# Group-normalised polynomial MLP, convolution and four-direction selective scan over images

A Trainium2 kernel in Tile, and a series of changes to it. Each change is traced through the code, then its result is given.

For each image `front` normalises, upsamples, squares and downsamples the input, convolves it and leaves `xs`, `z` and `x1` in DRAM; `finish` turns the scan's result into the output. Between them `scan` walks steps, six blocks per step and four units per block: ScalarE writes decays to PSUM, GpSimd forms driving terms, VectorE runs `tensor_tensor_scan`, and TensorE sums the products. In each unit three `slot` calls advance the generators `all_work`, `front` of the next image and `finish` of the previous one. While `beating` is set, stores passed to `later` wait in `put_off` until `send` issues them on the sync queue. The framework derives the semaphores from the written order of accesses and gives each tag its slots at the first write.

## The inputs

The reference program's inputs, by name, type and shape:

~~~text
x: float32 [16, 64, 64, 96]
L0_conv_W1: float32 [384, 96]
L0_conv_b1: float32 [384]
L0_conv_W2: float32 [96, 384]
L0_conv_b2: float32 [96]
L0_conv_coef: float32 [384, 3]
L1_conv_in_proj_w: float32 [384, 96]
L1_conv_conv_w: float32 [192, 1, 3, 3]
L1_conv_conv_b: float32 [192]
L1_conv_x_proj_weight: float32 [4, 38, 192]
L1_conv_dt_projs_weight: float32 [4, 192, 6]
L1_conv_dt_projs_bias: float32 [4, 192]
L1_conv_A_logs: float32 [768, 16]
L1_conv_Ds: float32 [768]
L1_conv_out_norm_w: float32 [192]
L1_conv_out_norm_b: float32 [192]
L1_conv_out_proj_w: float32 [96, 192]
~~~

## The kernel

This version passes the check below. Parts that the changes do not touch are left out, as marked.

~~~python
from contextlib import ExitStack
import numpy as np
import concourse.bass as bass
import concourse.tile as tile
from concourse import mybir
from concourse._compat import with_exitstack
F32 = mybir.dt.float32
AF = mybir.ActivationFunctionType
ALU = mybir.AluOpType
AX = mybir.AxisListType
PSUM = bass.MemoryType.PSUM
C = 96
HW = 64
L = HW * HW
UPS = 100
PP = 25
PG = 5
HB = 3
DI = 2 * C
NS = 16
ND = 4
RANK = 6
T = 1024
NT = L // T
NQ = 4
QT = T // NQ
TB = 512
GEPS = 1e-5
NEPS = 1e-5
BOTH = "natural_log_exp_and_others"
WAIT = -1
VEC = -2
LIGHT = -3
FILL = -4
# ... lines 35 to 39 left out
):
    nc = tc.nc
    B = x.shape[0]
    const = ctx.enter_context(tc.tile_pool(name="const", bufs=1))
    dram = ctx.enter_context(tc.tile_pool(name="dram", bufs=2, space=bass.MemoryType.DRAM))
    dimg = ctx.enter_context(tc.tile_pool(name="dimg", bufs=3, space=bass.MemoryType.DRAM))
    def load(src, name):
        t = const.tile(list(src.shape), F32, name=name)
        nc.sync.dma_start(out=t, in_=src)
        return t
# ... lines 50 to 62 left out
    zwt_s = const.tile([C, DI], F32, name="zwt_s")
    nc.sync.dma_start(out=zwt_s, in_=inpt[:, DI:2 * DI])
    half_s = const.tile([128, 128], F32, name="half_s")
    nc.vector.tensor_scalar(half_s, ident_s, 0.5, None, ALU.mult)
    nc.vector.tensor_scalar(dtw_s, dtw_s, 0.5, None, ALU.mult)
    one_s = const.tile([128, 1], F32, name="one_s")
    nc.gpsimd.memset(one_s, 1.0)
    eps_g = const.tile([128, 1], F32, name="eps_g")
    nc.gpsimd.memset(eps_g, GEPS)
    eps_n = const.tile([128, 1], F32, name="eps_n")
    nc.gpsimd.memset(eps_n, NEPS)
    mean_s = const.tile([128, C], F32, name="mean_s")
    nc.gpsimd.memset(mean_s, 1.0 / DI)
    w2c_s = const.tile([128, HB, C], F32, name="w2c_s")
    mt_s = const.tile([C, C], F32, name="mt_s")
    cb_s = const.tile([C, 1], F32, name="cb_s")
    wtap_s = const.tile([C, 9, DI], F32, name="wtap_s")
    pd_s = const.tile([128, 2, DI], F32, name="pd_s")
    ow_s = const.tile([128, 2, C], F32, name="ow_s")
    ob_s = const.tile([128, 2, C], F32, name="ob_s")
    ro_s = const.tile([128, C], F32, name="ro_s")
    with tc.tile_pool(name="setup", bufs=1) as sp, tc.tile_pool(name="setup_ps", bufs=1, space=PSUM) as spp:
        w1_r = sp.tile([128, HB, C], F32, name="w1_r")
        nc.sync.dma_start(out=w1_r, in_=w1)
        w2_r = sp.tile([128, HB, C], F32, name="w2_r")
        nc.sync.dma_start(out=w2_r, in_=w2t)
        cf = sp.tile([128, HB, 3], F32, name="cf")
        nc.sync.dma_start(out=cf, in_=coef)
        b2_r = sp.tile([C, 1], F32, name="b2_r")
        nc.sync.dma_start(out=b2_r, in_=b2)
        w2c1 = sp.tile([128, HB, C], F32, name="w2c1")
        cv = sp.tile([128, HB], F32, name="cv")
# ... lines 95 to 100 left out
        m_ps = spp.tile([C, C], F32, name="m_ps")
# ... lines 102 to 104 left out
        cb_ps = spp.tile([C, 1], F32, name="cb_ps")
# ... lines 106 to 108 left out
        inx = sp.tile([C, DI], F32, name="inx")
        nc.sync.dma_start(out=inx, in_=inpt[:, 0:DI])
        cw = sp.tile([C, 9, DI], F32, name="cw")
# ... lines 112 to 116 left out
        dsk_r = sp.tile([128, 2, ND], F32, name="dsk_r")
        nc.sync.dma_start(out=dsk_r, in_=dsk)
        dsum = sp.tile([128, 2], F32, name="dsum")
        nc.vector.tensor_reduce(dsum, dsk_r, AX.X, ALU.add)
        nc.vector.memset(dsum[0:64, 1:2], 1.0)
        on_r = sp.tile([128, 2, 2], F32, name="on_r")
        nc.sync.dma_start(out=on_r[:, :, 0], in_=onw)
        nc.sync.dma_start(out=on_r[:, :, 1], in_=onb)
        op_r = sp.tile([128, 2, C], F32, name="op_r")
        nc.sync.dma_start(out=op_r, in_=opt)
        for i in range(2):
            nc.vector.tensor_scalar(pd_s[:, i, :], pmat_s[:, i, :], dsum[:, i:i + 1], None, ALU.mult)
            nc.vector.tensor_scalar(ow_s[:, i, :], op_r[:, i, :], on_r[:, i, 0:1], None, ALU.mult)
            nc.vector.tensor_scalar(ob_s[:, i, :], op_r[:, i, :], on_r[:, i, 1:2], None, ALU.mult)
        nc.vector.memset(ob_s[64:128, 1, :], 0.0)
        nc.vector.tensor_copy(ob_s[64:128, 1, 0:64], ident_s[64:128, 64:128])
        nc.vector.memset(ro_s, 0.0)
        nc.vector.tensor_copy(ro_s[0:C, :], ident_s[0:C, 0:C])
        nc.vector.tensor_copy(ro_s[C:128, 64:C], ident_s[C:128, C:128])
    b16 = ctx.enter_context(tc.tile_pool(name="b16", bufs=1))
    b18 = ctx.enter_context(tc.tile_pool(name="b18", bufs=1))
    b2p = ctx.enter_context(tc.tile_pool(name="b2", bufs=12))
    small = ctx.enter_context(tc.tile_pool(name="small", bufs=1))
    lin = const.tile([C, C], F32, name="lin")
    banks = []
    put_off, beating = [], []
    def later(*args, **kwargs):
        if beating:
            put_off.append((args, kwargs))
        else:
            nc.sync.dma_start(*args, **kwargs)
    def send(kept=0):
        while len(put_off) > kept:
            args, kwargs = put_off.pop(0)
            nc.sync.dma_start(*args, **kwargs)
    def bank(shape, name):
        return banks[-1].tile(shape, F32, name=name, tag="bank")
    def piece(shape, name):
        return b2p.tile(shape, F32, name=name, tag="piece")
    def parts(out, in_, n=4, start=nc.sync.dma_start):
        step = L // n
        for i in range(n):
            start(out=out[:, step * i:step * i + step], in_=in_[:, step * i:step * i + step])
    def norm(xt, s=None):
        if s is None:
            s = small.tile([C, 8], F32, name="gs")
            for t in range(8):
                junk = piece([C, TB], "junk")
                nc.scalar.activation(junk, xt[:, TB * t:TB * t + TB], AF.Identity, accum_out=s[:, t:t + 1])
                if t < 7:
                    yield LIGHT
        m_ps = bank([C, 8], "m_ps")
        nc.tensor.matmul(m_ps, lhsT=gmask_s, rhs=s, start=True, stop=True)
        yield
        junk8 = small.tile([C, 8], F32, name="junk8")
        nmean = small.tile([C, 1], F32, name="nmean")
        nc.scalar.activation(junk8, m_ps, AF.Identity, scale=-1.0, accum_out=nmean)
        s2 = small.tile([C, 8], F32, name="gs2")
        for t in range(8):
            junk = piece([C, TB], "junk")
            nc.scalar.activation(
                junk, xt[:, TB * t:TB * t + TB], AF.Square, bias=nmean, accum_out=s2[:, t:t + 1]
            )
            if t < 7:
                yield LIGHT
        v_ps = bank([C, 8], "v_ps")
        nc.tensor.matmul(v_ps, lhsT=gmask_s, rhs=s2, start=True, stop=True)
        yield
        var = small.tile([C, 1], F32, name="var")
        nc.scalar.activation(junk8, v_ps, AF.Identity, accum_out=var)
        rg = small.tile([C, 1], F32, name="rg")
        nc.scalar.activation(var, var, AF.Ln, bias=eps_g[0:C])
        nc.scalar.activation(rg, var, AF.Exp, scale=-0.5)
        nb = small.tile([C, 1], F32, name="nb")
        nc.scalar.activation(nb, nmean, AF.Identity, scale=rg)
        return rg, nb
    def front(mi):
        x_h = x[mi]
        made = image[mi] = {
            "xs": dimg.tile([3, 128, L], F32, name="xs_d"),
            "z": dimg.tile([DI, L], F32, name="z_d"),
            "x1": dimg.tile([C, L], F32, name="x1_d"),
        }
        xt = b16.tile([C, L], F32, name="xt", tag="b16")
        parts(xt, xc[mi])
        for _ in range(2):
            yield
        rg, nb = yield from norm(xt)
        lin_ps = bank([C, C], "lin_ps")
        nc.scalar.activation(lin_ps, mt_s, AF.Identity, scale=rg)
        k_ps = bank([C, 1], "k_ps")
        nc.tensor.matmul(k_ps, lhsT=mt_s, rhs=nb, start=True, stop=True)
        yield VEC
        shift = small.tile([C, 1], F32, name="shift")
        nc.vector.tensor_add(shift, k_ps, cb_s)
        nc.vector.tensor_add(lin, lin_ps, ident_s[0:C, 0:C])
        s_d = dram.tile([UPS, HW, C], F32, name="s_d")
        def fetch_x(cg):
            xr = []
            for i in range(2):
                t = piece([128, 8, HW], "xr")
                for a in range(2):
                    c0 = 48 * a + 16 * cg + 8 * i
                    nc.sync.dma_start(out=t[64 * a:64 * a + 64], in_=x_h[:, c0:c0 + 8, :])
                xr.append(t)
            return xr
        def widen(t1, g):
            ps = bank([C, PG, UPS], "xu_ps")
            for p in range(PG):
                nc.tensor.matmul(
                    ps[:, p, :], lhsT=t1[:, PG * g + p, :], rhs=up_s[0:HW, :], start=True, stop=True
                )
            return ps
        def normed(ps):
            xu = piece([C, PG, UPS], "xu")
            nc.scalar.activation(xu, ps, AF.Identity, scale=rg, bias=nb)
            return xu
        t2 = []
        def narrow():
            d_ps = bank([128, PG * C], "d_ps")
            for a in range(2):
                nc.tensor.matmul(
                    d_ps[64 * a:64 * a + 64], lhsT=down_s, rhs=t2[a].rearrange("q p c -> q (p c)"),
                    start=True, stop=True, skip_group_check=True,
                )
            t2.clear()
            return d_ps
        def stow(sd, row):
            for a in range(2):
                later(
                    out=s_d[row + PG * a:row + PG * a + PG].rearrange("p j c -> j p c"),
                    in_=sd[64 * a:64 * a + 64].rearrange("j (p c) -> j p c", c=C),
                )
        def keep_o(o_ps):
            t2.append(piece([UPS, PG, C], "t2"))
            nc.scalar.copy(t2[-1], o_ps)
        u_ps, o_ps, d_ps, rows = None, None, None, []
        def empty(p0):
            nonlocal u_ps, o_ps, d_ps
            if u_ps is not None:
                for cg, ps in u_ps:
                    for a in range(2):
                        c0 = 48 * a + 16 * cg
                        nc.scalar.copy(t1[:, :, c0:c0 + 16], ps[a].rearrange("w c p -> w p c"))
            if o_ps is not None:
                t2.append(piece([UPS, PG, C], "t2"))
                nc.scalar.copy(t2[-1], o_ps)
            if d_ps is not None:
                sd = piece([128, PG * C], "sd")
                nc.scalar.copy(sd, d_ps)
                stow(sd, rows.pop(0))
            u_ps = o_ps = d_ps = None
        asked = [fetch_x(0), fetch_x(1)]
        yield
        for p0 in range(0, UPS, PP):
            t1 = b18.tile([HW, PP, C], F32, name="t1", tag="b18")
            for cg in range(3):
                empty(p0)
                xr = asked.pop(0)
                u_ps = [(cg, [bank([HW, 16, PP], "u_ps") for _ in range(2)])]
                for k in range(16):
                    for a in range(2):
                        on = slice(64 * a, 64 * a + 64)
                        nc.tensor.matmul(
                            u_ps[0][1][a][:, k, :], lhsT=xr[k // 8][on, k % 8, :], rhs=up_s[on, p0:p0 + PP],
                            start=True, stop=True,
                        )
                if cg == 0:
                    asked.append(fetch_x(2))
                yield
            empty(p0)
# ... lines 288 to 294 left out
                def grow(j):
                    h_ps.append(bank([128, PG * UPS], "h_ps"))
                    nc.tensor.matmul(
                        h_ps[j], lhsT=w1t_s[:, 128 * j:128 * (j + 1)],
                        rhs=xu.rearrange("c p q -> c (p q)"), start=True, stop=True,
                    )
                def square(j):
                    hsq.append(piece([128, PG * UPS], "hsq"))
                    nc.scalar.activation(hsq[j], h_ps[j], AF.Square, bias=b1_s[:, j:j + 1])
# ... lines 304 to 334 left out
        def fetch_s(first, n):
            t = b18.tile([UPS, n, C], F32, name="s", tag="b18")
            for k in range(0, n, 8):
                nc.sync.dma_start(out=t[:, k:k + 8, :], in_=s_d[:, first + k:first + k + 8, :])
            return t, first
        JS = 40
# ... lines 341 to 347 left out
        sums = small.tile([C, 8], F32, name="gs")
        done = {}
        def put(j0):
            nc.scalar.activation(
                x1v[:, :, j0:j0 + 8], done.pop(j0).rearrange("c w h -> c h w"), AF.Identity, bias=shift,
                accum_out=sums[:, j0 // 8:j0 // 8 + 1],
            )
# ... lines 355 to 376 left out
        xgp = b18.tile([C, HW + 2, HW + 2], F32, name="xgp", tag="b18")
# ... lines 378 to 385 left out
        for i, n, tiles, both in ((1, 64, 4, 4), (0, 128, 8, 0)):
            col = b16.tile([128, tiles * TB], F32, name="col", tag="b16")
            halves = [(n * k, t0) for k, t0 in enumerate((0, both)[:128 // n])]
            turned = None
            def turn(t, row, z):
                nc.scalar.copy(
                    col.rearrange("c (w h) -> c w h", w=HW)[:, :, 8 * t:8 * t + 8],
                    row.rearrange("c (h w) -> c w h", w=HW),
                )
                for p, t0 in halves:
                    cols = slice(TB * (t + t0), TB * (t + t0) + TB)
                    nc.sync.dma_start(out=made["xs"][2 * i, 0:n, cols], in_=row[p:p + n])
                    nc.sync.dma_start(out=made["z"][128 * i:128 * i + n, cols], in_=z[p:p + n])
            for t in range(tiles):
# ... lines 400 to 420 left out
                yield WAIT
                row, z = piece([128, TB], "row"), piece([128, TB], "z")
                nc.scalar.activation(row, c_ps.rearrange("c h w -> c (h w)"), AF.Silu, bias=convb_s[:, i:i + 1])
                nc.scalar.activation(z, z_ps.rearrange("c h w -> c (h w)"), AF.Silu)
# ... lines 425 to 428 left out
            if i == 0:
                parts(made["xs"][1], col, start=later)
            else:
                for p, t0 in halves:
                    to = made["xs"][2, 64:128, :].rearrange("c (w h) -> c w h", h=HW)
                    for w0 in range(0, HW, 16):
                        later(
                            out=to[:, w0:w0 + 16, 8 * t0:8 * t0 + 32],
                            in_=col[p:p + n].rearrange("c (w h) -> c w h", w=HW)[:, w0:w0 + 16, :],
                        )
    def finish(mi):
        y_d, xs_d, z_d, x1_d = (image[mi][k] for k in ("y", "xs", "z", "x1"))
        ycol = [b18.tile([128, L], F32, name="ycol0", tag="b18"), b16.tile([64, L], F32, name="ycol1", tag="b16")]
        send()
        parts(ycol[0], y_d[1, 0:128, :])
        parts(ycol[1], y_d[1, 128:DI, :], 2)
        def fetch_y(t):
            cols = slice(TB * t, TB * t + TB)
            y0, u0, yu = piece([128, TB], "y0"), piece([128, TB], "u0"), piece([128, TB], "yu")
            nc.sync.dma_start(out=y0, in_=y_d[0, 0:128, cols])
            nc.sync.dma_start(out=u0, in_=xs_d[0, :, cols])
            nc.sync.dma_start(out=yu[0:64], in_=y_d[0, 128:DI, cols])
            nc.sync.dma_start(out=yu[64:128], in_=xs_d[2, 0:64, cols])
            return y0, u0, yu
        def centre(t, ob, n):
            oc = slice(128 * ob, 128 * ob + n)
            y_ps = bank([n, 8, HW], "yc")
            y0, u0, yu = into
            for i, (w, of) in enumerate(((pmat_s[:, 0, oc], y0), (pd_s[:, 0, oc], u0), (pd_s[:, 1, oc], yu))):
                nc.tensor.matmul(
                    y_ps, lhsT=w, rhs=of.rearrange("c (h w) -> c h w", w=HW), start=(i == 0), stop=False
                )
            for i in range(2):
                nc.tensor.matmul(
                    y_ps.rearrange("c h w -> c w h"), lhsT=pmat_s[0:128 if i == 0 else 64, i, oc],
                    rhs=ycol[i].rearrange("c (w h) -> c w h", h=HW)[:, :, 8 * t:8 * t + 8],
                    start=False, stop=(i == 1),
                )
            return y_ps.rearrange("c h w -> c (h w)")
        def squared(yc, n):
            sq = piece([128, TB], "sq")
            nc.scalar.activation(sq[0:n], yc, AF.Square)
            return sq
        def scaled(yc, z, n):
            yz = piece([n, TB], "yz")
            nc.vector.tensor_mul(yz, yc, z)
            return yz
        def rooted(o_ps, r, z0, zx, rx):
            nc.vector.tensor_mul(rx[0:C], o_ps, r)
            e_ps = bank([C, TB], "oe_ps")
            for i, (w, of) in enumerate(((ob_s[:, 0, :], z0), (ob_s[:, 1, :], zx), (ro_s, rx))):
                nc.tensor.matmul(e_ps, lhsT=w, rhs=of, start=(i == 0), stop=(i == 2))
            return e_ps
        def fetch_z(t):
            cols = slice(TB * t, TB * t + TB)
            z0, zx, rx = piece([128, TB], "z0"), piece([128, TB], "zx"), piece([128, TB], "rx")
            nc.sync.dma_start(out=z0, in_=z_d[0:128, cols])
            nc.sync.dma_start(out=zx[0:64], in_=z_d[128:DI, cols])
            nc.sync.dma_start(out=zx[64:128], in_=x1_d[0:64, cols])
            nc.sync.dma_start(out=rx[C:128], in_=x1_d[64:C, cols])
            return z0, zx, rx
        into, left, e_ps = fetch_y(0), None, None
        for _ in range(2):
            yield
        for t in range(9):
            if left is not None:
                yield FILL
                e_ps = rooted(*left)
                yield
            if t < 8:
                yc0 = centre(t, 0, 128)
                z0, zx, rx = fetch_z(t)
            yield
            if e_ps is not None:
                o = piece([C, TB], "o")
                nc.scalar.copy(o, e_ps)
                later(out=out[mi, :, TB * t - TB:TB * t], in_=o)
            if t == 8:
                break
            if t % 2 == 0:
                yield
            sq0 = squared(yc0, 128)
            yc1 = centre(t, 1, 64)
            yield VEC
            yz0 = scaled(yc0, z0, 128)
            yield
            sq1 = squared(yc1, 64)
            v_ps = bank([C, TB], "v_ps")
            nc.tensor.matmul(v_ps, lhsT=mean_s, rhs=sq0, start=True, stop=False)
            nc.tensor.matmul(v_ps, lhsT=mean_s[0:64], rhs=sq1[0:64], start=False, stop=True)
            if t < 7:
                into = fetch_y(t + 1)
            yield VEC
            yz1 = scaled(yc1, zx[0:64], 64)
            yield
            r = sq0[0:C]
            nc.scalar.activation(r, v_ps, AF.Ln, bias=eps_n[0:C])
            nc.scalar.activation(r, r, AF.Exp, scale=-0.5)
            o_ps = bank([C, TB], "o_ps")
            for i, (yz, n) in enumerate(((yz0, 128), (yz1, 64))):
                nc.tensor.matmul(o_ps, lhsT=ow_s[0:n, i, :], rhs=yz, start=(i == 0), stop=(i == 1))
            left = o_ps, r, z0, zx, rx
    blocks = [(0, 0, 0), (0, 2, 0), (2, 0, 0), (2, 2, 1), (1, 0, 1), (1, 2, 1)]
    once = [(0, lc) for lc in range(NT)] + [(1, lc) for lc in range(NT - 1, -1, -1)]
    steps = [(mi,) + st for mi in range(B) for st in once]
    image = {}
    def scan():
        with ExitStack() as es:
            pj = es.enter_context(tc.tile_pool(name="sc_pj", bufs=1))
            up_ = es.enter_context(tc.tile_pool(name="sc_u", bufs=4))
            prp = es.enter_context(tc.tile_pool(name="sc_pr", bufs=2))
            cp = es.enter_context(tc.tile_pool(name="sc_bc", bufs=5))
            p3 = es.enter_context(tc.tile_pool(name="sc_3", bufs=4))
            p4 = es.enter_context(tc.tile_pool(name="sc_4", bufs=4))
            po = es.enter_context(tc.tile_pool(name="sc_o", bufs=2))
            p2 = es.enter_context(tc.tile_pool(name="sc_2", bufs=2))
            yp = es.enter_context(tc.tile_pool(name="sc_y", bufs=1))
            stp = es.enter_context(tc.tile_pool(name="sc_st", bufs=2))
            dctx = es.enter_context(tc.tile_pool(name="dctx", bufs=3, space=bass.MemoryType.DRAM))
            tasks = [(v, t) for v in (0, 2, 1) for t in (0, TB)]
            def open_step(st):
                ctxs[st].update(
                    rows=dctx.tile([2, 2 * NS, T], F32, name="rows"),
                    delta=[dctx.tile([128, T], F32, name=f"delta_d{v}") for v in range(3)],
                    dtu=[dctx.tile([128, T], F32, name=f"dtu_d{v}") for v in range(3)],
                    pr={},
                )
            def fetch_u(st, v, t):
                mi, _, lc = steps[st]
                uv = up_.tile([128, TB], F32, name="u")
                nc.sync.dma_start(out=uv, in_=image[mi]["xs"][v, :, lc * T + t:lc * T + t + TB])
                return uv
            def mix(st, us, ps):
                pair = steps[st][1]
                pp = ps.tile([128, TB], F32, name="pp", tag="g")
                for v in range(3):
                    nc.tensor.matmul(pp, lhsT=xpt_s[:, pair, v, :], rhs=us[v], start=(v == 0), stop=(v == 2))
                return pp
            def mixed(st, t, pp):
                pr = prp.tile([128, TB], F32, name="pr")
                nc.scalar.activation(pr, pp, AF.Identity, bias=bumps_s)
                for r in range(2):
                    later(
                        out=ctxs[st]["rows"][r, :, t:t + TB], in_=pr[64 * r:64 * r + 2 * NS, :]
                    )
                ctxs[st]["pr"][t] = pr
            def task(st, k, ps, make):
                v, t = tasks[k]
                ctx, pair = ctxs[st], steps[st][1]
                u = fetch_u(st, v, t)
                s = ps.tile([128, TB], F32, name="s", tag="g")
                nc.tensor.matmul(
                    s, lhsT=dtw_s[:, pair, v, :], rhs=ctx["pr"][t], start=True, stop=False, skip_group_check=True
                )
                yield
                e, d, m, w = (make(k) for k in ("e", "d", "m", "w"))
                yield
                nc.scalar.activation(m, s, AF.Abs, scale=2.0)
                nc.scalar.activation(e, m, AF.Exp, scale=-1.0)
                yield
                nc.scalar.activation(w, e, AF.Identity, bias=one_s)
                yield
                yield
                nc.scalar.activation(d, e, AF.Ln, bias=one_s)
                nc.scalar.activation(w, w, AF.Identity, scale=-1.0, bias=one_s)
                for by, of in ((half_s, m), (ident_s, w), (ident_s, e), (ident_s, d)):
                    nc.tensor.matmul(s, lhsT=by, rhs=of, start=False, stop=(of is d), skip_group_check=True)
                for _ in range(5):
                    yield
                dtu, delta = make("dtu"), make("delta")
                nc.vector.tensor_mul(dtu, s, u)
                nc.scalar.copy(delta, s)
                yield
                yield
                nc.sync.dma_start(out=ctx["dtu"][v][:, t:t + TB], in_=dtu)
                nc.sync.dma_start(out=ctx["delta"][v][:, t:t + TB], in_=delta)
            def near(name):
                return pj.tile([128, TB], F32, name=name)
            def all_work(mi_of):
                chain = [(st + (k > 5), k % 6) for st in range(len(steps)) for k in (3, 4, 5, 6, 7, 8)]
                current = task(*chain[0], gps, near)
                next(current)
                for b in range(len(chain)):
                    mine, bi = divmod(b, len(blocks))
                    more = mine + 1 < len(steps)
                    for p in range(3 * NQ):
                        if current is not None:
                            next(current, None)
                        if more and bi in (2, 3):
                            if p == 3:
                                if bi == 2:
                                    if steps[mine + 1][0] > mi_of():
                                        ahead_gen.drain()
                                        send()
                                    open_step(mine + 1)
                                us = [fetch_u(mine + 1, v, TB * (bi - 2)) for v in range(3)]
                            elif p == 10:
                                pp = mix(mine + 1, us, gps)
                            elif p == 11:
                                mixed(mine + 1, TB * (bi - 2), pp)
                        if p == 11:
                            current = None
                            if b + 1 < len(chain) and chain[b + 1][0] < len(steps):
                                current = task(*chain[b + 1], gps, near)
                                next(current)
                        yield
            def spread(out, what, ctx, bi, e):
                v, s0, r = blocks[bi]
                nc.sync.dma_start(
                    out=out,
                    in_=ctx[what][v][32 * (s0 + e):32 * (s0 + e) + 32, :].unsqueeze(1).to_broadcast([32, NQ, T]),
                )
            def fetch_dtu(ctx, bi):
                t = p2.tile([128, 2, T], F32, name="dtu")
                for e in range(2):
                    spread(t[:, e, :], "dtu", ctx, bi, e)
                return t
            def fetch_delta(ctx, bi, e):
                t = p3.tile([128, T], F32, name="delta")
                spread(t, "delta", ctx, bi, e)
                return t
            def fetch_bc(ctx, r, j, what):
                t = cp.tile([128, T], F32, name="bt" if what == 0 else "ct")
                first = NS * what + NQ * j
                nc.sync.dma_start(
                    out=t, in_=ctx["rows"][r, first:first + NQ, :].unsqueeze(0).to_broadcast([32, NQ, T])
                )
                return t
            ypart = {}
            def fetch_y0(lc, bi):
                y0 = yp.tile([128, 2 * QT], F32, name="y0")
                nc.sync.dma_start(out=y0, in_=ypart[lc, bi])
                return y0
# ... lines 662 to 666 left out
            far_w = b18.tile([128, 6, TB], F32, name="far_w", tag="b18")
            far = {k: far_w[:, i, :] for i, k in enumerate(("e", "d", "m", "w", "dtu", "delta"))}
            def begin(t, ps):
                us = [fetch_u(0, v, t) for v in range(3)]
                yield
                pp = mix(0, us, ps)
                yield
                mixed(0, t, pp)
                yield
                yield from task(0, t // TB, ps, far.get if t else near)
                if t == 0:
                    yield from task(0, 2, ps, near)
            open_step(0)
            with tc.tile_pool(name="side_ps", bufs=4, space=PSUM) as side:
# ... lines 681 to 692 left out
            banks.append(es.enter_context(tc.tile_pool(name="b_ps", bufs=2, space=PSUM)))
            aps = es.enter_context(tc.tile_pool(name="sc_aps", bufs=1, space=PSUM))
            yps = es.enter_context(tc.tile_pool(name="sc_yps", bufs=1, space=PSUM))
            gps = es.enter_context(tc.tile_pool(name="sc_gps", bufs=1, space=PSUM))
            y0s, states, ys = {}, [None] * len(blocks), {}
            def group(n, e):
                st, bi, _ = units[n]
                v, s0, r = blocks[bi]
                return 2 * steps[st][1] + r, s0 + e if v < 2 else 4 + e
            das, bs, odds = {}, {}, {}
            def decay(n, e):
                k, g = group(n, e)
                da = aps.tile([128, T], F32, name="da", tag=f"da{e}")
                nc.scalar.activation(da, deltas[n // NQ, e], AF.Exp, scale=a_s[:, k, g, units[n][2]:units[n][2] + 1])
                das[n, e] = da
            def drive(n):
                b = p4.tile([128, 2, T], F32, name="b")
                bt = bc[0, blocks[units[n][1]][2], units[n][2]]
                nc.gpsimd.tensor_mul(b, dtus[n // NQ], bt.unsqueeze(1).to_broadcast([128, 2, T]))
                bs[n] = b
            def recur(n, e, out):
                st, bi, j = units[n]
                pair = steps[st][1]
                da, b = das.pop((n, e)), bs[n][:, e, :]
                before = 0.0 if st % NT == 0 else states[bi][0][:, e, j:j + 1]
                if pair == 0:
                    nc.vector.tensor_tensor_scan(out, da, b, before, ALU.mult, ALU.add)
                else:
                    nc.vector.tensor_tensor_scan(out[:, ::-1], da[:, ::-1], b[:, ::-1], before, ALU.mult, ALU.add)
            def keep(n, e, h, copy):
                st, bi, j = units[n]
                if st % NT < NT - 1:
                    end = h[:, T - 1:T] if steps[st][1] == 0 else h[:, 0:1]
                    copy(states[bi][1][:, e, j:j + 1], end)
            def read_out(n):
                st, bi, j = units[n]
                _, pair, lc = steps[st]
                if j == 0:
                    ys[n // NQ] = yps.tile([128, 2, QT], F32, name="y")
# ... lines 732 to 745 left out
            def store(n):
                st, bi, _ = units[n]
                mi, pair, lc = steps[st]
                v, s0, r = blocks[bi]
                yt = yp.tile([128, 2, QT], F32, name="yt")
                nc.scalar.copy(yt, ys.pop(n // NQ))
                yield
                if pair == 0:
                    part = dram.tile([128, 2 * QT], F32, name="part", tag=f"part{lc}_{bi}")
                    ypart[lc, bi] = part
                    nc.sync.dma_start(out=part, in_=yt.rearrange("p e t -> p (e t)"))
                else:
                    g = s0 if v < 2 else 4
                    for q in range(NQ):
                        first = T * lc + QT * q
                        nc.sync.dma_start(
                            out=image[mi]["y"][r, 32 * g:32 * g + 64, first:first + QT].rearrange(
                                "(e c) t -> c e t", e=2
                            ),
                            in_=yt[32 * q:32 * q + 32, :, :],
                        )
            class Background:
                def __init__(self, gen):
                    self.gen, self.said, self.n = gen, None, 0
                def step(self):
                    self.said = next(self.gen, 0)
                    self.n += 1
                    if self.said == 0:
                        self.gen = None
                def at(self, position):
                    if self.gen is None:
                        return
                    if position == 2:
                        if self.said == LIGHT:
                            self.step()
                        if self.gen is not None and self.said not in (VEC, FILL) and (self.said != WAIT or j == NQ - 2):
                            self.step()
                    elif self.said == (VEC, FILL)[position] or (self.said == LIGHT and position == 1 and j >= 2):
                        self.step()
                def drain(self):
                    while self.gen is not None:
                        self.step()
            ahead_gen = behind_gen = Background(None)
            work = None
            def slot(position):
                back = ahead_gen if ahead_gen.gen is not None else behind_gen
                next(work, None)
                back.at(position)
            last = len(units) - 1
            work = all_work(lambda: mi)
            for n in range(2):
                drive(n)
            for e in range(2):
                decay(0, e)
            storing = None
            beating.append(True)
            for n, (st, bi, j) in enumerate(units):
                mi, pair, lc = steps[st]
                v, s0, r = blocks[bi]
                m = n // NQ
                if n % per_image == 0:
                    image[mi]["y"] = dram.tile([2, DI, L], F32, name="y_d")
                    behind_gen.drain()
                    send()
                    ahead_gen = behind_gen = Background(None)
                    if mi + 1 < B:
                        ahead_gen = Background(front(mi + 1))
                elif n % per_image == 2 and mi > 0:
                    behind_gen = Background(finish(mi - 1))
                if j == 0:
                    new = stp.tile([128, 2, NQ], F32, name="new", tag=f"st{bi}")
                    states[bi] = (states[bi][1] if states[bi] else None, new)
                if j == 0:
                    ahead = None
                    if bi + 1 < len(blocks):
                        ahead = ctxs[st], bi + 1
                    elif n + NQ <= last:
                        ahead = ctxs[st + 1], 0
                    if ahead:
                        dtus[m + 1] = fetch_dtu(*ahead)
                elif j < 3 and ahead:
                    deltas[m + 1, 2 - j] = fetch_delta(*ahead, 2 - j)
                odd_here = j == NQ - 1
                h = das[n, 1] if odd_here else bs[n][:, 1, :]
                recur(n, 1, h)
                if not odd_here:
                    decay(n + 1, 1)
                slot(0)
                if odd_here:
                    nc.vector.tensor_mul(bs[n][:, 1, :], h, bc[1, r, j])
                    keep(n, 1, h, nc.scalar.copy)
                    if n < last:
                        decay(n + 1, 1)
                if storing is not None:
                    next(storing, 0)
                    storing = None
                if not odd_here:
                    odds[n] = po.tile([128, T], F32, name="odd")
                    nc.gpsimd.tensor_mul(odds[n], h, bc[1, r, j])
                if n + 2 <= last:
                    drive(n + 2)
                states_of_odd, h = h, das[n, 0]
                recur(n, 0, h)
                if not odd_here:
                    keep(n, 1, states_of_odd, nc.vector.tensor_copy)
                if n >= 1 and j == 0:
                    storing = store(n - 1)
                    next(storing)
                slot(1)
                nc.vector.tensor_mul(bs[n][:, 0, :], h, bc[1, r, j])
                keep(n, 0, h, nc.scalar.copy)
                if n < last:
                    decay(n + 1, 0)
                read_out(n)
                due = list(put_off)
                slot(2)
                for one in due:
                    if put_off and put_off[0] is one:
                        send(len(put_off) - 1)
                if j == 1 and n + 3 <= last and steps[units[n + 3][0]][1] == 1:
                    st2, bi2, _ = units[n + 3]
                    y0s[steps[st2][2], bi2] = fetch_y0(steps[st2][2], bi2)
                at = n % per_step
                for what in range(2):
                    ahead_j = at - (2 * NQ - 1 + what)
                    if 0 <= ahead_j < NQ:
                        bc[what, 1, ahead_j] = fetch_bc(ctxs[st], 1, ahead_j, what)
                    ahead_j = at - (5 * NQ - 1 + what)
                    if 0 <= ahead_j < NQ and st + 1 < len(steps):
                        bc[what, 0, ahead_j] = fetch_bc(ctxs[st + 1], 0, ahead_j, what)
            send()
            beating.clear()
            for _ in store(last):
                pass
            behind_gen.drain()
            banks.pop()
    with tc.manual_schedule():
        with tc.tile_pool(name="first_ps", bufs=8, space=PSUM) as pool:
            banks.append(pool)
            for _ in front(0):
                pass
            banks.pop()
        scan()
        with tc.tile_pool(name="last_ps", bufs=8, space=PSUM) as pool:
# ... lines 890 to 893 left out
def _rows(edge):
    p, j = np.arange(UPS)[:, None], np.arange(HW)[None, :]
    k = np.arange(1, HW // 2 + 1)
    weight = np.where(k == HW // 2, edge, 1.0)
    at = (p * HW - j * UPS) % (UPS * HW)
    return 1.0 + 2.0 * np.cos(2 * np.pi * ((at[:, :, None] * k) % (UPS * HW)) / (UPS * HW)) @ weight
# ... lines 900 to 916 left out
def _blocks(a):
    return np.stack([a[0:128], np.concatenate([a[128:], a[128:]])], axis=1)
# ... lines 919 to 955 left out
def kernel(**inputs):
# ... lines 957 to 959 left out
    B = arrays["x"].shape[0]
    nc = bacc.Bacc("TRN2", target_bir_lowering=False, num_devices=1, dynamic_dma_scratch_size=1024)
    args = {
        k: nc.dram_tensor(f"in_{k}", a.shape, mybir.dt.from_np(a.dtype), kind="ExternalInput").ap()
        for k, a in arrays.items()
    }
    args["out"] = nc.dram_tensor("out_0", (B, C, L), F32, kind="ExternalOutput").ap()
# ... lines 967 to 972 left out
~~~

## The check

Each version is built for the chip and then run in the instruction-level simulator with its race detector on. The run must end, and the outputs must be finite and agree with the reference within bounds. A version can fail by a data race (a PSUM bank conflict among them), a semaphore race, a deadlock, NaN or inf, wrong values, a read of memory that it has not written, or a refusal by the build. The simulator fills memory that was never written with NaN and refuses most reads of bytes that still belong to an earlier tile. Tile gives a tile its slot at its first write; tiles of one tag take their slots in the order in which the code first writes them, while other ready work may be reordered; a deadlock over slots is found when the kernel is built.

## Change 1, to the kernel above

~~~diff
--- before.py
+++ after.py
@@ -823,19 +823,12 @@
                         ahead = ctxs[st + 1], 0
                     if ahead:
                         dtus[m + 1] = fetch_dtu(*ahead)
-                elif j < 3 and ahead:
-                    deltas[m + 1, 2 - j] = fetch_delta(*ahead, 2 - j)
                 odd_here = j == NQ - 1
                 h = das[n, 1] if odd_here else bs[n][:, 1, :]
                 recur(n, 1, h)
                 if not odd_here:
                     decay(n + 1, 1)
                 slot(0)
-                if odd_here:
-                    nc.vector.tensor_mul(bs[n][:, 1, :], h, bc[1, r, j])
-                    keep(n, 1, h, nc.scalar.copy)
-                    if n < last:
-                        decay(n + 1, 1)
                 if storing is not None:
                     next(storing, 0)
                     storing = None
@@ -846,7 +839,12 @@
                     drive(n + 2)
                 states_of_odd, h = h, das[n, 0]
                 recur(n, 0, h)
-                if not odd_here:
+                if odd_here:
+                    nc.vector.tensor_mul(bs[n][:, 1, :], states_of_odd, bc[1, r, j])
+                    keep(n, 1, states_of_odd, nc.scalar.copy)
+                    if n < last:
+                        decay(n + 1, 1)
+                else:
                     keep(n, 1, states_of_odd, nc.vector.tensor_copy)
                 if n >= 1 and j == 0:
                     storing = store(n - 1)
@@ -862,6 +860,8 @@
                 for one in due:
                     if put_off and put_off[0] is one:
                         send(len(put_off) - 1)
+                if j < 2 and ahead:
+                    deltas[m + 1, 1 - j] = fetch_delta(*ahead, 1 - j)
                 if j == 1 and n + 3 <= last and steps[units[n + 3][0]][1] == 1:
                     st2, bi2, _ = units[n + 3]
                     y0s[steps[st2][2], bi2] = fetch_y0(steps[st2][2], bi2)
~~~

The change issues `fetch_delta` at the end of units `j` 0 and 1, and in the last unit of a block moves the odd product, `keep` and `decay(n + 1, 1)` behind the even `recur`. Two things are to be checked: whether each `p3` slot that `fetch_delta` takes has had its last `decay` read, and whether `das[n, 1]` is fully read before `decay(n + 1, 1)` takes tag `da1`.

`p3` has `bufs=4`, and each block m owns two tiles, `deltas[m, 0]` and `deltas[m, 1]`. Unit n issues `decay(n + 1, e)`, so block m - 1 is last read in unit 4m - 2, and block m in unit 4m + 2. The new line writes `deltas[m + 1, 1]` at the end of unit 4m and `deltas[m + 1, 0]` at the end of unit 4m + 1. Two tiles of block m and two new ones make four, and both slots taken were block m - 1's, already read. The new pair is first read in unit 4m + 3. Its data is in DRAM early enough, because `task` stores `delta` beside `dtu`, and `fetch_dtu` already reads that block's `dtu` at the start of unit 4m.

Tag `da1` has one buffer in `aps`. With `j` 3, `recur(n, 1, h)` scans into `das[n, 1]` itself, and `states_of_odd` keeps that tile when `h` becomes `das[n, 0]`. The `tensor_mul` into `bs[n][:, 1, :]` and `keep(n, 1, states_of_odd, nc.scalar.copy)` both stand above `decay(n + 1, 1)`, so every read precedes the next first write of `da1`. The even `recur` between them uses `da0` and `bs[n][:, 0, :]`, and `read_out(n)` still follows both products.

Verdict: it passes the check.

Result: the version passed the check.

## Change 2, on top of change 1

~~~diff
--- before.py
+++ after.py
@@ -198,19 +198,16 @@
             "x1": dimg.tile([C, L], F32, name="x1_d"),
         }
         xt = b16.tile([C, L], F32, name="xt", tag="b16")
-        parts(xt, xc[mi])
-        for _ in range(2):
-            yield
+        for i in range(4):
+            cols = slice(L // 4 * i, L // 4 * (i + 1))
+            nc.sync.dma_start(out=xt[:, cols], in_=xc[mi][:, cols])
+            if i % 2:
+                yield
         rg, nb = yield from norm(xt)
         lin_ps = bank([C, C], "lin_ps")
         nc.scalar.activation(lin_ps, mt_s, AF.Identity, scale=rg)
         k_ps = bank([C, 1], "k_ps")
         nc.tensor.matmul(k_ps, lhsT=mt_s, rhs=nb, start=True, stop=True)
-        yield VEC
-        shift = small.tile([C, 1], F32, name="shift")
-        nc.vector.tensor_add(shift, k_ps, cb_s)
-        nc.vector.tensor_add(lin, lin_ps, ident_s[0:C, 0:C])
-        s_d = dram.tile([UPS, HW, C], F32, name="s_d")
         def fetch_x(cg):
             xr = []
             for i in range(2):
@@ -220,6 +217,12 @@
                     nc.sync.dma_start(out=t[64 * a:64 * a + 64], in_=x_h[:, c0:c0 + 8, :])
                 xr.append(t)
             return xr
+        asked = [fetch_x(0), fetch_x(1)]
+        yield VEC
+        shift = small.tile([C, 1], F32, name="shift")
+        nc.vector.tensor_add(shift, k_ps, cb_s)
+        nc.vector.tensor_add(lin, lin_ps, ident_s[0:C, 0:C])
+        s_d = dram.tile([UPS, HW, C], F32, name="s_d")
         def widen(t1, g):
             ps = bank([C, PG, UPS], "xu_ps")
             for p in range(PG):
@@ -266,8 +269,6 @@
                 nc.scalar.copy(sd, d_ps)
                 stow(sd, rows.pop(0))
             u_ps = o_ps = d_ps = None
-        asked = [fetch_x(0), fetch_x(1)]
-        yield
         for p0 in range(0, UPS, PP):
             t1 = b18.tile([HW, PP, C], F32, name="t1", tag="b18")
             for cg in range(3):
@@ -440,8 +441,15 @@
         y_d, xs_d, z_d, x1_d = (image[mi][k] for k in ("y", "xs", "z", "x1"))
         ycol = [b18.tile([128, L], F32, name="ycol0", tag="b18"), b16.tile([64, L], F32, name="ycol1", tag="b16")]
         send()
-        parts(ycol[0], y_d[1, 0:128, :])
-        parts(ycol[1], y_d[1, 128:DI, :], 2)
+        for i in range(3):
+            for half in range(2):
+                cols = slice(L // 4 * (2 * i + half), L // 4 * (2 * i + half + 1))
+                if i < 2:
+                    nc.sync.dma_start(out=ycol[0][:, cols], in_=y_d[1, 0:128, cols])
+                else:
+                    cols = slice(L // 2 * half, L // 2 * half + L // 2)
+                    nc.sync.dma_start(out=ycol[1][:, cols], in_=y_d[1, 128:DI, cols])
+            yield
         def fetch_y(t):
             cols = slice(TB * t, TB * t + TB)
             y0, u0, yu = piece([128, TB], "y0"), piece([128, TB], "u0"), piece([128, TB], "yu")
@@ -488,8 +496,7 @@
             nc.sync.dma_start(out=rx[C:128], in_=x1_d[64:C, cols])
             return z0, zx, rx
         into, left, e_ps = fetch_y(0), None, None
-        for _ in range(2):
-            yield
+        yield
         for t in range(9):
             if left is not None:
                 yield FILL
@@ -505,11 +512,11 @@
                 later(out=out[mi, :, TB * t - TB:TB * t], in_=o)
             if t == 8:
                 break
-            if t % 2 == 0:
+            if t % 3 == 0:
                 yield
             sq0 = squared(yc0, 128)
             yc1 = centre(t, 1, 64)
-            yield VEC
+            yield FILL
             yz0 = scaled(yc0, z0, 128)
             yield
             sq1 = squared(yc1, 64)
@@ -518,7 +525,7 @@
             nc.tensor.matmul(v_ps, lhsT=mean_s[0:64], rhs=sq1[0:64], start=False, stop=True)
             if t < 7:
                 into = fetch_y(t + 1)
-            yield VEC
+            yield FILL
             yz1 = scaled(yc1, zx[0:64], 64)
             yield
             r = sq0[0:C]
@@ -582,23 +589,24 @@
                 )
                 yield
                 e, d, m, w = (make(k) for k in ("e", "d", "m", "w"))
-                yield
+                for _ in range(2):
+                    yield
                 nc.scalar.activation(m, s, AF.Abs, scale=2.0)
                 nc.scalar.activation(e, m, AF.Exp, scale=-1.0)
-                yield
+                for _ in range(2):
+                    yield
                 nc.scalar.activation(w, e, AF.Identity, bias=one_s)
-                yield
-                yield
                 nc.scalar.activation(d, e, AF.Ln, bias=one_s)
+                for _ in range(3):
+                    yield
                 nc.scalar.activation(w, w, AF.Identity, scale=-1.0, bias=one_s)
                 for by, of in ((half_s, m), (ident_s, w), (ident_s, e), (ident_s, d)):
                     nc.tensor.matmul(s, lhsT=by, rhs=of, start=False, stop=(of is d), skip_group_check=True)
-                for _ in range(5):
+                for _ in range(3):
                     yield
                 dtu, delta = make("dtu"), make("delta")
                 nc.vector.tensor_mul(dtu, s, u)
                 nc.scalar.copy(delta, s)
-                yield
                 yield
                 nc.sync.dma_start(out=ctx["dtu"][v][:, t:t + TB], in_=dtu)
                 nc.sync.dma_start(out=ctx["delta"][v][:, t:t + TB], in_=delta)
@@ -789,8 +797,14 @@
             work = None
             def slot(position):
                 back = ahead_gen if ahead_gen.gen is not None else behind_gen
+                last_place = j == NQ - 1 and position == 2
+                if last_place:
+                    back.at(position)
                 next(work, None)
-                back.at(position)
+                if not last_place:
+                    back.at(position)
+                if back is ahead_gen and back.gen is None and position == 2:
+                    behind_gen.at(position)
             last = len(units) - 1
             work = all_work(lambda: mi)
             for n in range(2):
@@ -823,6 +837,8 @@
                         ahead = ctxs[st + 1], 0
                     if ahead:
                         dtus[m + 1] = fetch_dtu(*ahead)
+                elif j < 3 and ahead:
+                    deltas[m + 1, 2 - j] = fetch_delta(*ahead, 2 - j)
                 odd_here = j == NQ - 1
                 h = das[n, 1] if odd_here else bs[n][:, 1, :]
                 recur(n, 1, h)
@@ -860,8 +876,6 @@
                 for one in due:
                     if put_off and put_off[0] is one:
                         send(len(put_off) - 1)
-                if j < 2 and ahead:
-                    deltas[m + 1, 1 - j] = fetch_delta(*ahead, 1 - j)
                 if j == 1 and n + 3 <= last and steps[units[n + 3][0]][1] == 1:
                     st2, bi2, _ = units[n + 3]
                     y0s[steps[st2][2], bi2] = fetch_y0(steps[st2][2], bi2)
~~~

The change respaces the loads and yields of `front`, `finish` and `task`, reorders `slot`, and moves `fetch_delta` to the start of units `j` 1 and 2. Two things are to be checked: whether `task` reads `s` into `dtu` and `delta` before `mix` takes tag `g`, and whether `put_off` reads of `col` precede the `ycol` loads when `finish` starts in the `slot` call that ends `front`.

`task` now yields 1, 2, 2, 3, 3 and 1 times, 12 in all. Its creation at `p == 11` reaches the first yield, and the next block calls `next(current, None)` once at each `p`. After `p` 9 it stands at yield 11. At `p` 10 it runs `nc.vector.tensor_mul(dtu, s, u)` and `nc.scalar.copy(delta, s)`, and at `p` 11 the two stores. `mix` also runs at `p` 10, but below that `next`, so `pp` asks for the one slot of tag `g` after both reads of `s`.

`front` ends with four reads of `col` in `put_off`. If it ends at position 2, `slot` calls `behind_gen.at(position)` ahead of the `due` loop. The first step of `finish` runs `send()` with `kept` 0, which issues all entries, then loads `ycol[0]`; `ycol[1]` is written two yields later. So `col` is fully read, in written order, before `b16` passes on.

The deltas fetched in units 1 and 2 are first read in unit 3. With block m's pair they fill exactly `p3`'s four slots.

Verdict: it passes the check.

Result: the version passed the check.

## Change 3, to the kernel above

~~~diff
--- before.py
+++ after.py
@@ -439,7 +439,6 @@
     def finish(mi):
         y_d, xs_d, z_d, x1_d = (image[mi][k] for k in ("y", "xs", "z", "x1"))
         ycol = [b18.tile([128, L], F32, name="ycol0", tag="b18"), b16.tile([64, L], F32, name="ycol1", tag="b16")]
-        send()
         parts(ycol[0], y_d[1, 0:128, :])
         parts(ycol[1], y_d[1, 128:DI, :], 2)
         def fetch_y(t):
~~~

The change removes the `send()` call that `finish` makes before it loads the two `ycol` tiles. Two things are to be checked: whether every `put_off` read of `col` is issued before `ycol1` takes the one `b16` slot, and whether every `put_off` store into `xs_d` is issued before `finish` or `fetch_u` reads that data.

`front(mi + 1)` closes with `parts(made["xs"][1], col, start=later)`. `beating` is set, so four DMAs that read `col` enter `put_off`. Once `front` runs out inside `slot`, `behind_gen` is served; its `said` is None, so `finish(mi - 1)` takes its first step at position 2. In that unit `due = list(put_off)` stands before `slot(2)` and its sends after it. Had `front` ended in the previous unit's `slot(2)`, that unit's `due` was already taken without the four. Without `send()`, they are therefore issued after `parts(ycol[1], y_d[1, 128:DI, :], 2)`.

Pool `b16` has `bufs=1`. The first load of `ycol1` needs the slot that `col` holds; `col` gives it back only after its four reads; those reads stand behind the load on the same `nc.sync` queue, under `tc.manual_schedule()`. One slot, one holder and one waiter in front of the holder's reads close the circle.

The `xs_d` data is not the trouble. `finish` reads parts 0 and `2, 0:64`, which `turn` stores directly, and `fetch_u` of a new image follows `ahead_gen.drain()` and `send()`.

Verdict: it deadlocks.

Result: the version deadlocked.

~~~text
DeadlockException: Deadlock detected!
Tile ycol1_17187 (needed by I-17192, InstDMACopy from kernel.py::159) is waiting for a slot of tag 'b16' of pool 'b16' (bufs=1); all of that tag's slots are held by col_15918.
If the tiles on a line above must be live at the same time, raise bufs= for their tag or give some of them another tag.
  line 966, in kernel: with tile.TileContext(nc) as tc:
~~~

## Change 4, on top of change 2

~~~diff
--- before.py
+++ after.py
@@ -797,12 +797,8 @@
             work = None
             def slot(position):
                 back = ahead_gen if ahead_gen.gen is not None else behind_gen
-                last_place = j == NQ - 1 and position == 2
-                if last_place:
-                    back.at(position)
                 next(work, None)
-                if not last_place:
-                    back.at(position)
+                back.at(position)
                 if back is ahead_gen and back.gen is None and position == 2:
                     behind_gen.at(position)
             last = len(units) - 1
@@ -837,8 +833,6 @@
                         ahead = ctxs[st + 1], 0
                     if ahead:
                         dtus[m + 1] = fetch_dtu(*ahead)
-                elif j < 3 and ahead:
-                    deltas[m + 1, 2 - j] = fetch_delta(*ahead, 2 - j)
                 odd_here = j == NQ - 1
                 h = das[n, 1] if odd_here else bs[n][:, 1, :]
                 recur(n, 1, h)
@@ -876,6 +870,8 @@
                 for one in due:
                     if put_off and put_off[0] is one:
                         send(len(put_off) - 1)
+                if j < 2 and ahead:
+                    deltas[m + 1, 1 - j] = fetch_delta(*ahead, 1 - j)
                 if j == 1 and n + 3 <= last and steps[units[n + 3][0]][1] == 1:
                     st2, bi2, _ = units[n + 3]
                     y0s[steps[st2][2], bi2] = fetch_y0(steps[st2][2], bi2)
~~~

The change makes `slot` always advance `work` before `back`, and moves `fetch_delta` from the start of units `j` 1 and 2 to the end of units `j` 0 and 1. Two things are to be checked: whether `task` has stored both halves of `delta` before the earlier `fetch_delta` reads them, and whether `p3`'s four slots cover the deltas live at that point.

`chain` runs one `task` per block: `v` 2's second half in block 0, `v` 1's halves in blocks 1 and 2, the next step's `v` 0 halves in blocks 3 and 4, and its first `v` 2 half in block 5. `fetch_delta` first needs `v` 2 in block 1, `v` 1 in block 3 and the next `v` 0 in block 5. The last half's store is issued at `p` 11 of the block before, ahead of unit 0's end. Queue order alone would not protect this, as the Trainium skill's page "DMA: Bandwidth & Descriptors" states, but store and fetch share a DRAM tile, and the framework's wait follows their written order.

`p3` has four slots. At the ends of units 0 and 1 the current block's two deltas are still needed, through `decay(n + 1, e)` of unit 2. The block before was last read in its own unit 2, so its two slots serve the new pair.

In `slot`, `task`, `mix` and `mixed` use `gps`, `pj`, `up_` and `prp`, while `back` uses other pools. If `front` ends there, `finish` still calls `send()` before its loads.

Verdict: it passes the check.

Result: the version passed the check.

## Change 5, to the kernel above

~~~diff
--- before.py
+++ after.py
@@ -198,19 +198,16 @@
             "x1": dimg.tile([C, L], F32, name="x1_d"),
         }
         xt = b16.tile([C, L], F32, name="xt", tag="b16")
-        parts(xt, xc[mi])
-        for _ in range(2):
-            yield
+        for i in range(4):
+            cols = slice(L // 4 * i, L // 4 * (i + 1))
+            nc.sync.dma_start(out=xt[:, cols], in_=xc[mi][:, cols])
+            if i % 2:
+                yield
         rg, nb = yield from norm(xt)
         lin_ps = bank([C, C], "lin_ps")
         nc.scalar.activation(lin_ps, mt_s, AF.Identity, scale=rg)
         k_ps = bank([C, 1], "k_ps")
         nc.tensor.matmul(k_ps, lhsT=mt_s, rhs=nb, start=True, stop=True)
-        yield VEC
-        shift = small.tile([C, 1], F32, name="shift")
-        nc.vector.tensor_add(shift, k_ps, cb_s)
-        nc.vector.tensor_add(lin, lin_ps, ident_s[0:C, 0:C])
-        s_d = dram.tile([UPS, HW, C], F32, name="s_d")
         def fetch_x(cg):
             xr = []
             for i in range(2):
@@ -220,6 +217,12 @@
                     nc.sync.dma_start(out=t[64 * a:64 * a + 64], in_=x_h[:, c0:c0 + 8, :])
                 xr.append(t)
             return xr
+        asked = [fetch_x(0), fetch_x(1)]
+        yield VEC
+        shift = small.tile([C, 1], F32, name="shift")
+        nc.vector.tensor_add(shift, k_ps, cb_s)
+        nc.vector.tensor_add(lin, lin_ps, ident_s[0:C, 0:C])
+        s_d = dram.tile([UPS, HW, C], F32, name="s_d")
         def widen(t1, g):
             ps = bank([C, PG, UPS], "xu_ps")
             for p in range(PG):
~~~

The change splits the `xt` load around its yields and adds a request of `fetch_x(0)` and `fetch_x(1)` ahead of `yield VEC`, leaving the later assignment of `asked` in place. Two things are to be checked: whether all `xr` tiles written by both requests can get and give back slots of tag `piece`, and whether `asked.pop(0)` hands each `cg` its own channels.

`b2p` has `bufs=12`. Each `fetch_x` writes two `xr` tiles, so the request ahead of `yield VEC` writes four and the later one four more; `fetch_x(2)` at `cg` 0 brings the sum to ten. The first four have no reader, because `asked` is assigned anew before any `pop`. Their only accesses are their load DMAs, so each slot comes back when those loads complete. The `junk` tiles of `norm` before them are likewise written once and never read. None of these slots waits for an instruction that stands behind the one asking for it.

The later line replaces the list and does not extend it. In the first `p0`, `asked.pop(0)` gives the second request's `fetch_x(0)` at `cg` 0 and `fetch_x(1)` at `cg` 1, and the appended `fetch_x(2)` arrives at `cg` 2. Loads start at `48 * a + 16 * cg + 8 * i`, and `empty` copies to `48 * a + 16 * cg`, so channels agree.

The `xt` quarters cover the same columns, with two yields as before, ahead of `norm`. `shift`, `lin` and `s_d` are still set after `yield VEC`.

Verdict: it passes the check.

Result: the version passed the check.

## Change 6, to the kernel above

~~~diff
--- before.py
+++ after.py
@@ -518,7 +518,7 @@
             nc.tensor.matmul(v_ps, lhsT=mean_s[0:64], rhs=sq1[0:64], start=False, stop=True)
             if t < 7:
                 into = fetch_y(t + 1)
-            yield VEC
+            yield FILL
             yz1 = scaled(yc1, zx[0:64], 64)
             yield
             r = sq0[0:C]
@@ -572,7 +572,7 @@
                         out=ctxs[st]["rows"][r, :, t:t + TB], in_=pr[64 * r:64 * r + 2 * NS, :]
                     )
                 ctxs[st]["pr"][t] = pr
-            def task(st, k, ps, make):
+            def task(st, k, ps, make, late=False):
                 v, t = tasks[k]
                 ctx, pair = ctxs[st], steps[st][1]
                 u = fetch_u(st, v, t)
@@ -582,14 +582,16 @@
                 )
                 yield
                 e, d, m, w = (make(k) for k in ("e", "d", "m", "w"))
-                yield
+                for _ in range(1 if late else 2):
+                    yield
                 nc.scalar.activation(m, s, AF.Abs, scale=2.0)
                 nc.scalar.activation(e, m, AF.Exp, scale=-1.0)
-                yield
+                for _ in range(1 if late else 2):
+                    yield
                 nc.scalar.activation(w, e, AF.Identity, bias=one_s)
-                yield
-                yield
                 nc.scalar.activation(d, e, AF.Ln, bias=one_s)
+                for _ in range(2 if late else 3):
+                    yield
                 nc.scalar.activation(w, w, AF.Identity, scale=-1.0, bias=one_s)
                 for by, of in ((half_s, m), (ident_s, w), (ident_s, e), (ident_s, d)):
                     nc.tensor.matmul(s, lhsT=by, rhs=of, start=False, stop=(of is d), skip_group_check=True)
~~~

The change turns one `VEC` yield of `finish` into `FILL`, and gives `task` a `late` parameter that sets the yields between its activations. Two things are to be checked: whether the twelve `next(current, None)` calls of a block carry `task` through its final `dma_start` calls, and whether `dtu` and `delta` are taken from `s` before `mix` puts `pp` in tag `g`.

`all_work` creates every `task` without `late`, so the yields number 1, 2, 2 and 3, then five in `for _ in range(5)`, then two after `nc.scalar.copy(delta, s)`: 15. The `next` at creation reaches yield 1, and the twelve calls at `p` 0 to 11 reach yield 13, the last of the five. At `p == 11`, `current = None` drops the generator. Neither the lines that make `dtu` and `delta` nor their `dma_start` calls run for any task of `chain`.

`chain[0]` is task 3: `v` 2, `t` 512. `begin` stores the first half of `ctx["dtu"][2]` through `yield from task(0, 2, ps, near)`, but columns 512 to 1023 are never written. In block 1, with `j` 0, `fetch_dtu` for block 2 spreads all 1024 columns and reads NaN. `delta` has the same hole, but `fetch_delta` comes in later units.

At the second place `s` is last touched by the matmuls at `p` 7, so `mix` at `p` 10 displaces nothing; `dtu` and `delta` are never taken at all. The `FILL` yield belongs to `finish`, which starts only with the second image.

Verdict: it produces NaN or inf.

Result: the version produced NaN or inf.

~~~text
NonfiniteError: dtu_d2_2091 has 65536 nan elements, 50%
~~~

## Change 7, to the kernel above

~~~diff
--- before.py
+++ after.py
@@ -135,7 +135,8 @@
         nc.vector.tensor_copy(ro_s[C:128, 64:C], ident_s[C:128, C:128])
     b16 = ctx.enter_context(tc.tile_pool(name="b16", bufs=1))
     b18 = ctx.enter_context(tc.tile_pool(name="b18", bufs=1))
-    b2p = ctx.enter_context(tc.tile_pool(name="b2", bufs=12))
+    b16b = ctx.enter_context(tc.tile_pool(name="b16b", bufs=1))
+    b2p = ctx.enter_context(tc.tile_pool(name="b2", bufs=4))
     small = ctx.enter_context(tc.tile_pool(name="small", bufs=1))
     lin = const.tile([C, C], F32, name="lin")
     banks = []
@@ -151,8 +152,26 @@
             nc.sync.dma_start(*args, **kwargs)
     def bank(shape, name):
         return banks[-1].tile(shape, F32, name=name, tag="bank")
+    ring, taken, fixed = [], [0], ("y0", "u0", "yu", "z0", "zx", "rx", "sq0", "o")
     def piece(shape, name):
-        return b2p.tile(shape, F32, name=name, tag="piece")
+        if not ring or name in ("t2", "sd", "sq1", "yz"):
+            return b2p.tile(shape, F32, name=name, tag="piece")
+        if name in fixed:
+            at = fixed.index(name)
+        else:
+            at = taken[0] % len(ring)
+            taken[0] += 1
+        t = ring[at][0:shape[0], 0:int(np.prod(shape[1:]))]
+        return t if len(shape) == 2 else t.rearrange("p (a b) -> p a b", b=shape[2])
+    def widen_ring(pool, tag):
+        wide = pool.tile([128, 8, TB], F32, name="wide", tag=tag)
+        ring[:] = [wide[:, i, :] for i in range(8)]
+    ycol0 = {}
+    def fetch_ycol0(mi, k):
+        if mi not in ycol0:
+            ycol0[mi] = b16b.tile([128, L], F32, name="ycol0", tag="b16b")
+        cols = slice(TB * k, TB * k + TB)
+        nc.sync.dma_start(out=ycol0[mi][:, cols], in_=image[mi]["y"][1, 0:128, cols])
     def parts(out, in_, n=4, start=nc.sync.dma_start):
         step = L // n
         for i in range(n):
@@ -192,6 +211,7 @@
         return rg, nb
     def front(mi):
         x_h = x[mi]
+        widen_ring(b16b, "b16b")
         made = image[mi] = {
             "xs": dimg.tile([3, 128, L], F32, name="xs_d"),
             "z": dimg.tile([DI, L], F32, name="z_d"),
~~~

The change cuts `b2p` to four buffers, adds pool `b16b` and helper `fetch_ycol0`, and lets `piece` hand out views of a `wide` tile that `front` makes through `widen_ring`. Two things are to be checked: whether each `ring` view, `xr` included, has had its last read before its place is rewritten, and whether `put_off` stores from `sd` and `o` are issued before their bytes are reused.

`fixed` puts `y0`, `u0`, `yu` at ring places 0, 1, 2. `squared` asks for the name `"sq"`, which is neither in `fixed` nor among the names left to `b2p`, so it takes `taken[0] % len(ring)`. `finish` makes two `sq` per `t` and no other rotating piece. With c the count at its start, `sq0` lands on place (c + 2t) % 8. An even c hits place 0 in two of the eight `t`; an odd c hits place 1 in two.

In that `t`, `centre(t, 0, 128)` reads `into`, then `sq0 = squared(yc0, 128)` overwrites `y0` or `u0`, and then `yc1 = centre(t, 1, 64)` reads it again. All are accesses to `wide`, ordered as written, so nothing races and nothing is unwritten; `yc1` is finite but wrong and reaches `out` through `v_ps` and `yz1`. The first `p0`'s six `xr` views do fit the eight places.

`sd` stays in `b2p`, its slot held until its store. `o` is ring place 7, so a `sq` landing there before its put-off store is issued spoils it by the same rotation.

Verdict: it gives wrong values.

Result: the version gave wrong values.

~~~text
output 0 (16, 64, 64, 96): relative error 7.327e-01 (under 2e-2 is asked for); farthest at (15, 17, 0, 19): 11.004109382629395 for -2.798424243927002
~~~
